# A change to a kernel

A Trainium2 kernel in raw Bass. Each change is traced through the code before it is run; then its result is given, and at the end why.

## The inputs

From the reference program:

~~~python
kernel_name = 'mk_sandwich_d1_jaxref_r4_c83c6a'
~~~

The reference program's inputs, by name, type and shape:

~~~text
L0_attn_x: float32 [1, 4096, 512]
L0_attn_A_log: float32 [512, 16]
L0_attn_D_skip: float32 [512]
L0_attn_W_x: float32 [512, 96]
L0_attn_W_dt: float32 [64, 512]
L0_attn_b_dt: float32 [512]
L0_ffn_gate_w: float32 [512, 8]
L0_ffn_w1: float32 [8, 512, 2048]
L0_ffn_b1: float32 [8, 2048]
L0_ffn_w2: float32 [8, 2048, 512]
L0_ffn_b2: float32 [8, 512]
L0_ffn_wd: float32 [8, 512, 32]
L0_ffn_wu: float32 [8, 32, 512]
L0_ffn_sw1: float32 [512, 2048]
L0_ffn_sb1: float32 [2048]
L0_ffn_sw2: float32 [2048, 512]
L0_ffn_sb2: float32 [512]
L0_ffn_swd: float32 [512, 32]
L0_ffn_swu: float32 [32, 512]
~~~

## The kernel

This version passes the check below. Parts that the changes do not touch are left out, as marked.

~~~python
from contextlib import ExitStack
import concourse.bass as bass
from concourse import mybir
F32 = mybir.dt.float32
F32R = mybir.dt.float32r
I32 = mybir.dt.int32
ALU = mybir.AluOpType
ACT = mybir.ActivationFunctionType
AXX = mybir.AxisListType.X
P = 128
T, D = 4096, 512
NS, RANK = 16, 64
DT = D // P
CH = 512
CT = CH // P
NCH = T // CH
NT = T // P
E, K = 8, 2
CAP = int(T * 1.25 / E)
SLOTS = K * CAP
FF, LR = 4 * D, 32
FC = FF // P
# ... lines 23 to 30 left out
def in_pairs(eng, body, first, last, peel=1):
# ... lines 32 to 34 left out
    with eng.Fori(first + peel, last) as i:
# ... lines 36 to 41 left out
def staged(eng, *stages):
# ... lines 43 to 48 left out
    for c in range(NCH, NCH + max(lag for lag, _ in stages)):
# ... lines 50 to 52 left out
def prepare(nc, sem, const, x, A_log, D_skip, W_x, W_dt, b_dt, dt_d, dtx_d, bc_d, skip_d):
    ident, A_neg, eps = const["ident"], const["A_neg"], const["eps"]
    NX = RANK + 2 * NS
    with ExitStack() as ctx:
        def sb(name, shape, dt=F32):
            return ctx.enter_context(nc.sbuf_tensor(name, shape, dt))
        def two(name, shape):
            return [sb(f"{name}{q}", shape) for q in range(2)]
        wx = sb("wx", [P, DT, NX])
        wdt = sb("wdt", [RANK, D])
        bdt = sb("bdt", [P, DT])
        alog = sb("alog", [P, DT, NS])
        dbc = sb("dbc", [P, D])
        xin, xn, xnT = two("xin", [P, CT, D]), two("xn", [P, CT, D]), two("xnT", [P, DT, CH])
        st, mv = two("st", [P, CT, 6]), two("mv", [P, CT, 2])
        sd, rstd, nmr = two("sd", [P, CT]), two("rstd", [P, CT]), two("nmr", [P, CT])
        xpT = two("xpT", [NX, CH])
        au = two("au", [P, DT, CH])
        w1 = two("w1", [P, DT, CH])
        lg = two("lg", [P, DT, CH])
        rz = two("rz", [P, DT, CH])
        dx = two("dx", [P, DT, CH])
        sk = two("sk", [P, CT, D])
        psT = [ctx.enter_context(nc.psum_tensor(f"a_psT{q}", [P, CH], F32)) for q in range(2)]
        psX = ctx.enter_context(nc.psum_tensor("a_psX", [P, CH], F32))
        psZ = ctx.enter_context(nc.psum_tensor("a_psZ", [P, DT, CH], F32))
# ... lines 79 to 87 left out
        g_sp, g_pool, g_dve = (sem(f"a_gate_{n}") for n in ("sp", "pool", "dve"))
# ... lines 89 to 92 left out
        def _(sp):
# ... lines 94 to 116 left out
        def _(pool):
            nc.gpsimd.memset(ident[:, :], 0.0).then_inc(s_ident0, 1)
            nc.gpsimd.memset(eps[:, :], EPS).then_inc(s_eps, 1)
            pool.wait_ge(s_ident0, 1)
            nc.gpsimd.affine_select(out=ident[:, :], in_=ident[:, :], compare_op=ALU.not_equal, fill=1.0,
# ... lines 122 to 129 left out
            def rest(i, q):
                c = i * 2 + q
                pool.wait_ge(s_d, c + 1)
                nc.gpsimd.tensor_tensor(au[q][:, :, :], au[q][:, :, :], w1[q][:, :, :], ALU.subtract).then_inc(s_n, 1)
# ... lines 134 to 138 left out
        def _(act):
# ... lines 140 to 159 left out
            def project(i, q):
# ... lines 161 to 164 left out
                nc.scalar.copy(xpT[q][:, :], psX[0:NX, :]).then_inc(s_xpT, 1)
# ... lines 166 to 180 left out
        def _(dve):
# ... lines 182 to 233 left out
        def _(pe):
            pe.wait_ge(s_ident, 1)
            pe.wait_ge(s_w, 64)
            def body(i, q):
                c = i * 2 + q
                pe.wait_ge(s_xn, (c + 1) * CT)
                for d in range(DT):
                    after(pe, s_xnT, c * DT + d - 1)
                    for t in range(CT):
                        last = nc.tensor.transpose(psT[d % 2][:, t * P:(t + 1) * P],
                                                   xn[q][:, t, d * P:(d + 1) * P], ident[:, :])
                    last.then_inc(s_xT, 1)
                after(pe, s_xpT, c)
                for d in range(DT):
                    pe.wait_ge(s_xnT, c * DT + d + 1)
                    last = nc.tensor.matmul(psX[0:NX, :], wx[:, d, :], xnT[q][:, d, :],
                                            start=(d == 0), stop=(d == DT - 1))
                last.then_inc(s_xp, 1)
                pe.wait_ge(s_xpT, c + 1)
                after(pe, s_rz, c * DT)
                for d in range(DT):
                    last = nc.tensor.matmul(psZ[:, d, :], wdt[:, d * P:(d + 1) * P], xpT[q][0:RANK, :],
                                            start=True, stop=True)
                last.then_inc(s_z, 1)
            staged(pe, (1, body))
def scan(nc, sem, const, x, dt_d, dtx_d, bc_d, skip_d, x1_d):
    ident, A_neg, eps, mv1 = const["ident"], const["A_neg"], const["eps"], const["mv_x1"]
    NU = NS * DT
    NU_, NH_, NP_ = 3, 6, 6
    with ExitStack() as ctx:
        def sb(name, shape, dt=F32):
            return ctx.enter_context(nc.sbuf_tensor(name, shape, dt))
        def two(name, shape):
            return [sb(f"{name}{q}", shape) for q in range(2)]
        dts, dtx = two("dts", [P, DT, CH]), two("dtxs", [P, DT, CH])
        Bs = two("Bs", [NS, CH])
        Cb = two("Cb", [P, NS, CH])
        skp, xr = two("skp", [P, CT, D]), two("xr", [P, CT, D])
# ... lines 272 to 276 left out
        ys = sb("ys", [P, CT, D])
        yo = two("yo", [P, CT, D])
# ... lines 279 to 283 left out
        psY = [ctx.enter_context(nc.psum_tensor(f"b_psY{t}", [P, D], F32)) for t in range(CT)]
# ... lines 285 to 295 left out
        def _(sp):
            def load(i, q):
# ... lines 298 to 307 left out
                rows = bass.ds(c * CH, CH)
                sp.dma_start(skp[q][:, :, :], skip_d[rows, :].rearrange("(t p) d -> p t d", p=P))\
                    .then_inc(s_pl[q], 16)
                sp.dma_start(xr[q][:, :, :], x[rows, :].rearrange("(t p) d -> p t d", p=P)).then_inc(s_pl[q], 16)
# ... lines 312 to 322 left out
        def _(act):
# ... lines 324 to 328 left out
            def keep(c, k):
                act.wait_ge(s_h, c * NU + k + 1)
                nc.scalar.copy(carry[:, k:k + 1], h[(k % NH_)][:, CH - 1:CH]).then_inc(s_ca, 1)
# ... lines 332 to 358 left out
        def _(dve):
# ... lines 360 to 377 left out
            def take(c, q):
# ... lines 379 to 381 left out
                for t in range(CT):
                    nc.vector.tensor_tensor(ys[:, t, :], psY[t][:, :], skp[q][:, t, :], ALU.add).then_inc(s_ys, 1)
# ... lines 384 to 442 left out
            stats_x1(NCH - 1, 1)
            aggregate_x1(NCH - 1)
        @block.gpsimd
        def _(pool):
            nc.gpsimd.memset(sel[:, :, :], 0.0).then_inc(s_sel0, 1)
            pool.wait_ge(s_sel0, 1)
            nc.gpsimd.affine_select(out=sel[:, :, :], in_=sel[:, :, :], compare_op=ALU.not_equal, fill=1.0,
                                    base=0, pattern=[[-1, NS], [0, P]], channel_multiplier=1).then_inc(s_sel, 1)
            def body(i, q):
                c = i * 2 + q
                pool.wait_ge(s_ld[q], (i + 1) * 64)
                for k in range(NU):
                    g = c * NU + k
                    pool.wait_ge(s_h, g + 1)
                    if k >= NP_:
                        pool.wait_ge(s_y, g - NP_ + 1)
                    else:
                        after(pool, s_y, c * NU)
                    nc.gpsimd.tensor_tensor(pr[k % NP_][:, :], h[k % NH_][:, :], Cb[q][:, k // DT, :], ALU.mult)\
                        .then_inc(s_p, 1)
            in_pairs(pool, body, 0, NCH // 2)
        @block.tensor
        def _(pe):
            pe.wait_ge(s_sel, 1)
            def spread(c, q, n):
                if n >= 2:
                    pe.wait_ge(s_u, c * NU + (n - 1) * DT)
                else:
                    after(pe, s_u, c * NU)
                nc.tensor.matmul(psB[n % 2][:, :], sel[:, n, :], Bs[q][:, :], start=True, stop=True).then_inc(s_bb, 1)
            def body(i, q):
                c = i * 2 + q
                pe.wait_ge(s_ld[q], (i + 1) * 64)
                spread(c, q, 0)
                spread(c, q, 1)
                for k in range(NU):
                    n, d = k // DT, k % DT
                    if k == 0:
                        after(pe, s_ys, c * CT)
                    pe.wait_ge(s_p, c * NU + k + 1)
                    for t in range(CT):
                        last = nc.tensor.matmul(psY[t][:, d * P:(d + 1) * P], pr[k % NP_][:, t * P:(t + 1) * P],
                                                ident[:, :], start=(k == 0), stop=(k == NU - 1),
                                                skip_group_check=True)
                    last.then_inc(s_y, 1)
                    if d == DT - 1 and n + 2 < NS:
                        spread(c, q, n + 2)
            in_pairs(pe, body, 0, NCH // 2)
J = FC + 1
BT = 4
SB = T // (BT * P)
# ... lines 494 to 499 stand in the diff
PICKED = 4 + 6 * K
LEAD, TRAIL = 3, 2
def experts(nc, sem, const, w, x1_d, xt_d, sh_d, y_d):
    ident, eps, mv1 = const["ident"], const["eps"], const["mv_x1"]
    wgt, row_g = const["wgt"], const["row_g"]
    with ExitStack() as ctx:
        def sb(name, shape, dt=F32, where=ctx):
            return where.enter_context(nc.sbuf_tensor(name, shape, dt))
# ... lines 508 to 514 stand in the diff
        hl = [sb(f"hl{q}", [P, 512], F32R) for q in range(2)]
        raw = [sb(f"raw{q}", [P, 512]) for q in range(RING)]
        xrow = [sb(f"xrow{q}", [P, D]) for q in range(2)]
        yst = [sb(f"yst{q}", [P, D]) for q in range(2)]
        b2bc = sb("b2bc", [P, D])
        lg = sb("lg", [P, NT, E])
        b1T = sb("b1T", [P, (E + 1) * FC])
        b1e = sb("b1e", [P, FC])
        graw = sb("graw", [P, DT, E])
        rs1, nm1 = sb("rs1", [P, NT]), sb("nm1", [P, NT])
        slot_tok = sb("slot_tok", [P, E * ST])
        idx = sb("idx", [P, ST], I32)
        rt = ExitStack()
        OH = sb("OH", [P, K, NT, E], F32, rt)
        RA = sb("RA", [P, K, NT, E], F32, rt)
        RB = sb("RB", [P, K, NT, E], F32, rt)
        U, ones = sb("U", [P, P], F32, rt), sb("ones", [P, P], F32, rt)
        m8, r8, w8 = sb("m8", [P, NT], F32, rt), sb("r8", [P, NT], F32, rt), sb("w8", [P, E], F32, rt)
        mx, pos = sb("mx", [P, K, NT], F32, rt), sb("pos", [P, K, NT], F32, rt)
        tok, tok_f = sb("tok", [P, NT], I32, rt), sb("tok_f", [P, NT], F32, rt)
        count_i = RA[:, :, :, :].rearrange("p k t e -> p (k t e)").bitcast(I32)[:, 0:P]
        count_f = U
        late = RB[:, 1, :, :].rearrange("p t e -> p (t e)").bitcast(I32)
        row_i = late[:, 0:K * NT].rearrange("p (k t) -> p k t", k=K)
        hl_i = late[:, K * NT:3 * K * NT].rearrange("p (h k t) -> p h k t", h=2, k=K)
        hl_f = RA[:, :, :, :].rearrange("p k t e -> p (k t e)")[:, 0:2 * K * NT]\
            .rearrange("p (h k t) -> p h k t", h=2, k=K)
        rt.close()
        X.append((sb("Xch", [P, DT, 256], F32R), sb("Xcl", [P, DT, 256], F32R)))
        low1 = [xrow[0][:, k * P:(k + 1) * P] for k in range(HOT)]
        high1 = [xrow[1][:, k * P:k * P + E * ST] for k in range(HOT)]
        psH = [ctx.enter_context(nc.psum_tensor(f"c_psH{q}", [P, 512], F32)) for q in range(2)]
        psT = [ctx.enter_context(nc.psum_tensor(f"c_psT{q}", [P, DT, P], F32)) for q in range(2)]
        psY = [ctx.enter_context(nc.psum_tensor(f"c_psY{t}", [P, D], F32)) for t in range(BT)]
        s_raw = [sem(f"c_raw{q}") for q in range(RING)]
        s_xrow = [sem(f"c_xrow{q}") for q in range(2)]
        s_xg = [sem(f"c_gathered{q}") for q in range(2)]
        s_xts = [sem(f"c_xt_stored{q}") for q in range(2)]
        s_yst = [sem(f"c_y_stored{q}") for q in range(2)]
        s_whi, s_wlo, s_pad, s_gin, s_ghi, s_glo = (
            sem(f"c_{n}") for n in ("weights_hi", "weights_lo", "pad", "gate_in", "gate_hi", "gate_lo"))
        s_bin, s_bt, s_b1, s_b2, s_sd, s_rs, s_nm = (
            sem(f"c_{n}") for n in ("b1_in", "b1_turned", "b1", "b2", "std", "rstd", "nmr"))
        s_norm, s_T, s_xhi, s_xlo = (sem(f"c_{n}") for n in ("normed", "turned", "x_hi", "x_lo"))
        s_mm1, s_gelu, s_hhi, s_hlo, s_mm2, s_yev = (
            sem(f"c_{n}") for n in ("hidden", "gelu", "h_hi", "h_lo", "mm2", "y_out"))
        s_lT, s_lP, s_lg = (sem(f"c_{n}") for n in ("logits_T", "logits_turned", "logits"))
        s_rc, s_v, s_ex, s_cum, s_rows, s_low, s_high, s_add, s_idx = (
            sem(f"c_{n}") for n in ("router_consts", "router_step", "router_exp", "cumulated",
                                    "rows", "low_one_hot", "high_one_hot", "slots_added", "expert_slots"))
        s_cf, s_st = sem("c_counts"), sem("c_slot_tokens")
        s_b1e = sem("c_b1_expert")
        g_sp, g_pool, g_pe, g_act, g_dve = (sem(f"c_gate_{n}") for n in ("sp", "pool", "pe", "act", "dve"))
        block = ctx.enter_context(nc.Block("experts"))
        def shared(b):
            return dict(B=b, t0=b * BT, th=b * (BT // 2), n=BT, gathered=False)
        def expert(e, k):
            o, n = EB[k]
            return dict(B=e * 3 + SB + k, t0=e * ST + NT + o, th=e * (ST // 2) + (NT + o) // 2, n=n,
                        gathered=True)
        X_OF = (2, 0, 1)
        def piece(wset, w_):
            W1, W2, WD, WU = wset
            r = raw[w_ % RING]
# ... lines 579 to 594 stand in the diff
            def at(a):
                return a[bass.ds(e, 1), :, :].rearrange("o r c -> (o r) c")
            return at(w["w1"]), at(w["w2"]), at(w["wd"]), at(w["wu"])
        SHARED_W = (w["sw1"], w["sw2"], w["swd"], w["swu"])
        y_v = y_d.rearrange("(e j p) d -> e p j d", e=E, j=ST)
        @block.sync
        def _(sp):
# ... lines 602 to 608 stand in the diff
                    load_chunk(s, wset, j)
            def row_in(b, t):
                at, q = shared(b), t % 2
                pass_gate(sp, s_T, at["t0"] + t - 1, g_sp)
                pass_gate(sp, s_xts[q], (at["th"] + t // 2) * 16, g_sp)
                sp.dma_start(xrow[q][:, :], x1_d[bass.ds(b * (BT * P) + t * P, P), :]).then_inc(s_xrow[q], 16)
            def row_out(b, t):
                q = t % 2
                pass_gate(sp, s_norm, b * BT + t + 1, g_sp)
                sp.dma_start(xt_d[bass.ds(b * (BT * P) + t * P, P), :], xrow[q][:, :]).then_inc(s_xts[q], 16)
            def rows(b):
                for t in range(BT):
                    row_in(b, t)
                    row_out(b, t)
            def store(at, dest):
                for t in range(at["n"]):
                    pass_gate(sp, s_yev, at["t0"] + t + 1, g_sp)
                    sp.dma_start(dest(t), yst[t % 2][:, :]).then_inc(s_yst[t % 2], 16)
            def store_shared(b):
                store(shared(b), lambda t: sh_d[bass.ds(b * (BT * P) + t * P, P), :])
            def store_expert(e, k):
                store(expert(e, k), lambda t: y_v[bass.ds(e, 1), :, EB[k][0] + t, :].rearrange("o p d -> (o p) d"))
            def bias2(e, at):
                pass_gate(sp, s_yev, at["t0"], g_sp)
                sp.dma_start(b2bc[:, :], w["b2"][bass.ds(e, 1), :].rearrange("o d -> (o d)").partition_broadcast(P))\
                    .then_inc(s_b2, 16)
            sp.dma_start(raw[0][:, 0:P], w["b1"].rearrange("e (c p) -> (e c) p", p=P)).then_inc(s_bin, 16)
            sp.dma_start(raw[1][0:FC, 0:P], w["sb1"].rearrange("(c p) -> c p", p=P)).then_inc(s_bin, 16)
            sp.dma_start(b2bc[:, :], w["sb2"].partition_broadcast(P)).then_inc(s_b2, 16)
            sp.dma_start(graw[:, :, :], w["gate"].rearrange("(a p) e -> p a e", p=P)).then_inc(s_gin, 16)
            rows(0)
            sp.wait_ge(s_bt, 2)
            for j in range(J):
                load_chunk(0, SHARED_W, j)
                if j - 2 in FRONT:
                    row_in(1, FRONT.index(j - 2))
                if j - 4 in FRONT:
                    row_out(1, FRONT.index(j - 4))
            row_out(1, BT - 1)
            with sp.Fori(1, SB - 1) as b:
                store_shared(b - 1)
                rows(b + 1)
            store_shared(SB - 2)
            load_pieces(1, weights_of(0))
            store_shared(SB - 1)
            bias2(0, expert(0, 0))
            store_expert(0, 0)
            store_expert(0, 1)
            def steady(e):
                load_pieces(e + 1, weights_of(e))
                store_expert(e - 1, 2)
                bias2(e, expert(e, 0))
                store_expert(e, 0)
                store_expert(e, 1)
            with sp.Fori(1, E) as e:
                steady(e)
            store_expert(E - 1, 2)
            for q in range(2):
                sp.wait_ge(s_yst[q], (NT + E * ST) // 2 * 16)
                sp.wait_ge(s_xts[q], NT // 2 * 16)
# ... lines 669 to 676 stand in the diff
            def convert_chunk(s, j, old=None):
                for w_ in pieces_of(j):
                    convert(s, w_, None if old is None else old["B"] * J + j + 1)
            def normalise(b, t):
                at = shared(b)
                pass_gate(act, s_xrow[t % 2], (at["th"] + t // 2 + 1) * 16, g_act)
                col = b * BT + t
                nc.scalar.activation(xrow[t % 2][:, :], xrow[t % 2][:, :], ACT.Identity,
                                     bias=nm1[:, bass.ds(col, 1)], scale=rs1[:, bass.ds(col, 1)]).then_inc(s_norm, 1)
            def x_hi(at, xb, used, t):
                act.wait_ge(s_T, at["t0"] + t + 1)
                if used is not None:
                    after(act, s_mm1, used)
                nc.scalar.copy(X[xb][0][:, :, t * P:(t + 1) * P], psT[t % 2][:, :, :]).then_inc(s_xhi, 1)
            def run(at, b1, logits=False, nxt=None, wset=None, lead=False, extra=None):
                G, n = at["B"] * J, at["n"]
                for j in range(J):
                    if lead and j + LEAD < J:
                        convert_chunk(0, j + LEAD)
                    if nxt and nxt[3] and j + 1 in FRONT:
                        nxt[3](FRONT.index(j + 1))
# ... lines 698 to 706 stand in the diff
                        nc.scalar.activation(h32[:, 0:n * P], psH[j % 2][:, 0:n * P], ACT.Gelu,
                                             bias=b1[:, j - 1:j]).then_inc(s_gelu, 1)
                    if nxt and j - 1 in FRONT and FRONT.index(j - 1) < nxt[0]["n"]:
                        x_hi(*nxt[:3], FRONT.index(j - 1))
                    if extra and j in extra:
                        extra[j]()
                    if wset is not None and j >= TRAIL:
                        convert_chunk(wset, j - TRAIL, at)
                if wset is not None:
                    for j in range(J - TRAIL, J):
                        convert_chunk(wset, j, at)
# ... lines 718 to 724 stand in the diff
                x_hi(shared(0), 0, None, t)
            act.wait_ge(s_bt, 1)
            nc.scalar.copy(b1T[:, 0:E * FC], psH[0][:, 0:E * FC]).then_inc(s_b1, 1)
            act.wait_ge(s_bt, 2)
            nc.scalar.copy(b1T[:, E * FC:], psH[1][:, 0:FC]).then_inc(s_b1, 1)
            act.wait_ge(s_b1, 2)
            for j in range(LEAD):
                convert_chunk(0, j)
            def shared_block(b, q, **more):
                run(shared(b), b1T[:, E * FC:], logits=True,
                    nxt=(shared(b + 1), 1 - q, b * J, lambda t: normalise(b + 1, t)), **more)
            shared_block(0, 0, lead=True)
            with act.Fori(0, SB // 2 - 1) as i:
                shared_block(i * 2 + 1, 1)
                shared_block(i * 2 + 2, 0)
            def exponentials():
                act.wait_ge(s_v, 2)
                nc.scalar.activation(lg[:, :, :], lg[:, :, :], ACT.Exp).then_inc(s_ex, 1)
            run(shared(SB - 1), b1T[:, E * FC:], logits=True, wset=1, extra={2: exponentials})
            for t in range(EB[0][1]):
                x_hi(expert(0, 0), X_OF[0], None, t)
            def expert_blocks(e, last=False):
                def nxt(e_, k):
                    return (expert(e_, k), X_OF[k], (expert(e_, k)["B"] - 2) * J, None)
                pass_gate(act, s_gelu, expert(e, 0)["B"] * J, g_act)
                nc.scalar.copy(b1e[:, :], b1T[:, bass.ds(e * FC, FC)]).then_inc(s_b1e, 1)
                act.wait_ge(s_b1e, e + 1)
                run(expert(e, 0), b1e, nxt=nxt(e, 1))
                run(expert(e, 1), b1e, nxt=nxt(e, 2))
                if last:
                    run(expert(e, 2), b1e)
                else:
                    run(expert(e, 2), b1e, nxt=nxt(e + 1, 0), wset=e + 2)
            with act.Fori(0, E - 1) as e:
                expert_blocks(e)
            expert_blocks(E - 1, last=True)
        @block.gpsimd
# ... lines 762 to 768 stand in the diff
                at = expert(e, k)
                pass_gate(pool, s_T, at["t0"] + t - 1, g_pool)
                nc.gpsimd.indirect_dma_start(
                    out=xrow[t % 2][:, :], out_offset=None, in_=xt_d[:, :],
                    in_offset=bass.IndirectOffsetOnAxis(ap=idx[:, EB[k][0] + t:EB[k][0] + t + 1], axis=0),
                    bounds_check=T - 1).then_inc(s_xg[t % 2], 16)
            def slots(e):
                pass_gate(pool, s_idx, e + 1, g_pool)
            nc.gpsimd.memzero(L1h[:, :, :]).then_inc(s_pad, 1)
            nc.gpsimd.memzero(L1l[:, :, :]).then_inc(s_pad, 1)
            nc.gpsimd.memset(U[:, :], 1.0).then_inc(s_rc, 1)
            nc.gpsimd.memset(ones[:, :], 1.0).then_inc(s_rc, 1)
            nc.gpsimd.iota(tok[:, :], [[P, NT]], base=0, channel_multiplier=1).then_inc(s_rc, 1)
            nc.gpsimd.iota(count_i, [[1, P]], base=0, channel_multiplier=0).then_inc(s_rc, 1)
            for e in range(E):
                nc.gpsimd.memset(w8[:, e:e + 1], float(E - e)).then_inc(s_rc, 1)
            pool.wait_ge(s_rc, 4 + E)
# ... lines 786 to 792 stand in the diff
            for j in range(J):
                lows(1, j)
            for q in range(2):
                pool.wait_ge(s_xts[q], NT // 2 * 16)
            slots(0)
            for t in range(EB[0][1]):
                gather(0, 0, t)
            def steady(e, last=False):
                for k in (1, 2):
                    for t in range(EB[k][1]):
                        gather(e, k, t)
                if last:
                    return
                slots(e + 1)
                for t in range(EB[0][1]):
                    gather(e + 1, 0, t)
                for j in range(J):
                    lows(e + 2, j)
            with pool.Fori(0, E - 1) as e:
                steady(e)
            steady(E - 1, last=True)
        @block.vector
        def _(dve):
            def x_lo(at, xb, t):
                dve.wait_ge(s_xhi, at["t0"] + t + 1)
                cols = slice(t * P, (t + 1) * P)
                nc.vector.tensor_tensor(X[xb][1][:, :, cols], psT[t % 2][:, :, :], X[xb][0][:, :, cols].bitcast(F32),
                                        ALU.subtract).then_inc(s_xlo, 1)
# ... lines 821 to 834 stand in the diff
                                              psH[0][:, 0:BT * E].rearrange("p (t e) -> p t e", e=E)).then_inc(s_lg, 1)
                    if nxt and j - 1 in FRONT and FRONT.index(j - 1) < nxt[0]["n"]:
                        x_lo(*nxt, FRONT.index(j - 1))
                    if extra and j in extra:
                        for part in extra[j]:
                            part()
                dve.wait_ge(s_mm2, G + J)
                dve.wait_ge(s_b2, bias_count)
                for t in range(n):
                    after(dve, s_yst[t % 2], (at["th"] + t // 2) * 16)
                    nc.vector.tensor_tensor(yst[t % 2][:, :], psY[t][:, :], b2bc[:, :], ALU.add).then_inc(s_yev, 1)
            count = [0]
            def step(ins):
                count[0] += 1
                ins.then_inc(s_v, 1)
                dve.wait_ge(s_v, count[0])
            def over_e(a):
                return a.unsqueeze(2).to_broadcast([P, NT, E])
            v = nc.vector
            w8b = w8[:, :].unsqueeze(1).to_broadcast([P, NT, E])
            def less_max():
                dve.wait_ge(s_lg, SB)
                dve.wait_ge(s_rc, 5 + E)
                v.tensor_copy(tok_f[:, :], tok[:, :]).then_inc(s_cf, 1)
                step(v.tensor_reduce(m8[:, :], lg[:, :, :], AXX, ALU.max))
                step(v.tensor_tensor(lg[:, :, :], lg[:, :, :], over_e(m8[:, :]), ALU.subtract))
            def probabilities():
                dve.wait_ge(s_ex, 1)
                step(v.tensor_reduce(m8[:, :], lg[:, :, :], AXX, ALU.add))
                step(v.reciprocal(r8[:, :], m8[:, :]))
                step(v.tensor_tensor(lg[:, :, :], lg[:, :, :], over_e(r8[:, :]), ALU.mult))
            def pick(k):
                step(v.tensor_reduce(wgt[:, k, :], lg[:, :, :], AXX, ALU.max))
                step(v.tensor_tensor(RB[:, k, :, :], lg[:, :, :], over_e(wgt[:, k, :]), ALU.is_equal))
                step(v.tensor_tensor(RB[:, k, :, :], RB[:, k, :, :], w8b, ALU.mult))
                step(v.tensor_reduce(mx[:, k, :], RB[:, k, :, :], AXX, ALU.max))
                step(v.tensor_tensor(OH[:, k, :, :], RB[:, k, :, :], over_e(mx[:, k, :]), ALU.is_equal))
                if k + 1 < K:
                    step(v.scalar_tensor_tensor(lg[:, :, :], OH[:, k, :, :], -2.0, lg[:, :, :], ALU.mult, ALU.add))
                else:
                    assert count[0] == PICKED
            def totals():
                dve.wait_ge(s_cum, 1)
                v.tensor_copy(count_f[:, :], count_i).then_inc(s_cf, 1)
                dve.wait_ge(s_cf, 2)
                step(v.tensor_copy(RB[:, :, :, :].rearrange("p k t e -> p (k t e)"),
                                   psT[1][:, :, :].rearrange("p a b -> p (a b)")))
            def sums(k):
                for e in range(E):
                    step(v.tensor_tensor_scan(RA[:, k, :, e], ones[:, 0:NT], RB[:, k, :, e], 0.0, ALU.mult, ALU.add))
            def places():
                step(v.tensor_tensor(RA[:, :, :, :], RA[:, :, :, :], RB[:, :, :, :], ALU.subtract))
# ... lines 887 to 940 left out
                1: (less_max,), 4: (probabilities,), 5: (lambda: pick(0),), 6: (lambda: pick(1),),
                9: (totals, lambda: sums(0)), 10: (lambda: sums(1),), 11: (places,), 12: (table_rows,)})
            find_slots()
            for t in range(EB[0][1]):
                x_lo(expert(0, 0), X_OF[0], t)
            def expert_blocks(e, last=False):
                run(expert(e, 0), (e + 2) * 16, nxt=(expert(e, 1), X_OF[1]))
                run(expert(e, 1), (e + 2) * 16, nxt=(expert(e, 2), X_OF[2]))
                if not last:
                    expert_slots(e + 1)
                run(expert(e, 2), (e + 2) * 16, nxt=None if last else (expert(e + 1, 0), X_OF[0]))
            with dve.Fori(0, E - 1) as e:
                expert_blocks(e)
            expert_blocks(E - 1, last=True)
        @block.tensor
        def _(pe):
            def turn(at, t):
                if at["gathered"]:
                    pe.wait_ge(s_xg[t % 2], (at["th"] - NT // 2 + t // 2 + 1) * 16)
                else:
                    pe.wait_ge(s_norm, at["t0"] + t + 1)
                after(pe, s_xlo, at["t0"] + t - 1)
                for d in range(DT):
                    last = nc.tensor.transpose(psT[t % 2][:, d, :], xrow[t % 2][:, d * P:(d + 1) * P], ident[:, :])
                last.then_inc(s_T, 1)
            def products(out, pairs):
                n = 3 * len(pairs)
                i = 0
                for (ah, al), (bh, bl) in pairs:
                    for a, b in ((ah, bh), (ah, bl), (al, bh)):
                        last = nc.tensor.matmul(out, a, b, start=(i == 0), stop=(i == n - 1))
                        i += 1
                return last
            def run(at, xb, s, logits=False, nxt=None, extra=None):
                G, n = at["B"] * J, at["n"]
                Xh, Xl = X[xb]
                cols = slice(0, n * P)
                def up(j):
                    pe.wait_ge(s_wlo, s * PIECES + (4 if j == 0 else 4 + 2 * j))
                    after(pe, s_gelu, G + j - 1 if j >= 2 else G)
                    if j == 0:
                        pe.wait_ge(s_xlo, at["t0"] + n)
                        wh, wl = L1h, L1l
                        if logits:
                            pe.wait_ge(s_glo, 1)
                    else:
                        wh, wl = W1h[:, j - 1, :, :], W1l[:, j - 1, :, :]
                    if logits and j == 2:
                        pe.wait_ge(s_lg, at["B"] + 1)
                    products(psH[j % 2][:, cols], [((wh[:, d, :], wl[:, d, :]), (Xh[:, d, cols], Xl[:, d, cols]))
                                                   for d in range(DT)]).then_inc(s_mm1, 1)
                def down(j):
# ... lines 993 to 1005 stand in the diff
                    if j + 1 < J:
                        up(j + 1)
                    if logits and j == 0:
# ... lines 1009 to 1015 stand in the diff
                        turn(nxt, t)
                    if extra and j in extra:
                        extra[j]()
                    down(j)
            for t in range(BT):
                turn(shared(0), t)
            pe.wait_ge(s_bin, 32)
            nc.tensor.transpose(psH[0][:, 0:P], raw[0][:, 0:P], ident[:, :]).then_inc(s_bt, 1)
            nc.tensor.transpose(psH[1][:, 0:FC], raw[1][0:FC, 0:P], ident[0:FC, 0:FC]).then_inc(s_bt, 1)
            pe.wait_ge(s_b1, 2)
            def shared_block(b, q):
                run(shared(b), q, 0, logits=True, nxt=shared(b + 1))
            shared_block(0, 0)
            with pe.Fori(0, SB // 2 - 1) as i:
                shared_block(i * 2 + 1, 1)
                shared_block(i * 2 + 2, 0)
            def cumulate():
                pe.wait_ge(s_v, PICKED)
                pe.wait_ge(s_rc, 5 + E)
                flat = OH[:, :, :, :].rearrange("p k t e -> p (k t e)")
                nc.tensor.matmul(psT[0][:, :, :].rearrange("p a b -> p (a b)"), U[:, :], flat, start=True, stop=True)
                nc.tensor.matmul(psT[1][:, :, :].rearrange("p a b -> p (a b)"), ones[:, :], flat,
                                 start=True, stop=True).then_inc(s_cum, 1)
            run(shared(SB - 1), 1, 0, logits=True, extra={8: cumulate})
            for g in range(K * NT):
                pe.wait_ge(s_low, g + 1)
                pe.wait_ge(s_high, g + 1)
                nc.tensor.matmul(psT[0][:, 0, 0:E * ST], low1[g % HOT], high1[g % HOT],
                                 start=(g == 0), stop=(g == K * NT - 1)).then_inc(s_add, 1)
            for t in range(EB[0][1]):
                turn(expert(0, 0), t)
            def expert_blocks(e, last=False):
                run(expert(e, 0), X_OF[0], e + 1, nxt=expert(e, 1))
                run(expert(e, 1), X_OF[1], e + 1, nxt=expert(e, 2))
                run(expert(e, 2), X_OF[2], e + 1, nxt=None if last else expert(e + 1, 0))
            with pe.Fori(0, E - 1) as e:
                expert_blocks(e)
            expert_blocks(E - 1, last=True)
def combine(nc, sem, const, x1_d, sh_d, y_d, out):
    wgt, row_g, eps = const["wgt"], const["row_g"], const["eps"]
    N, G = 6, 2
    NG = NT // G
    with ExitStack() as ctx:
        def ring(name, *shape):
            return [ctx.enter_context(nc.sbuf_tensor(f"d_{name}{q}", [P, G, *shape], F32)) for q in range(N)]
        y0, y1, shr, x1r = ring("y0", D), ring("y1", D), ring("sh", D), ring("x1", D)
        st, mv, sd, rs, nm = ring("st", 6), ring("mv", 2), ring("sd"), ring("rs"), ring("nm")
        s_g0, s_g1, s_l, s_o = ([sem(f"d_{n}{q}") for q in range(N)]
                                for n in ("first_gathered", "second_gathered", "loaded", "stored"))
        s_a, s_b, s_c, s_st, s_mv, s_sd, s_rs, s_nm, s_n, s_x = (
            sem(f"d_{n}") for n in ("w0y0", "w1y1", "sum", "stats", "meanvar", "std", "rstd", "nmr", "normed", "x2"))
        block = ctx.enter_context(nc.Block("combine"))
        @block.sync
        def _(sp):
            def rows(a, g):
                return a[g * G * P:(g + 1) * G * P, :].rearrange("(t p) d -> p t d", p=P)
            def store(g):
                sp.wait_ge(s_x, (g + 1) * G)
                sp.dma_start(rows(out, g), y0[g % N][:, :, :]).then_inc(s_o[g % N], 16)
            for g in range(NG):
                q = g % N
                after(sp, s_x, (g - N + 1) * G)
                sp.dma_start(shr[q][:, :, :], rows(sh_d, g)).then_inc(s_l[q], 16)
                sp.dma_start(x1r[q][:, :, :], rows(x1_d, g)).then_inc(s_l[q], 16)
# ... lines 1080 to 1086 left out
        def _(pool):
            for g in range(NG):
                q = g % N
                after(pool, s_o[q], g // N * 16)
                for k, (dst, s_g) in enumerate(((y0, s_g0), (y1, s_g1))):
                    for t in range(G):
                        nc.gpsimd.indirect_dma_start(
                            out=dst[q][:, t, :], out_offset=None, in_=y_d[:, :],
                            in_offset=bass.IndirectOffsetOnAxis(ap=row_g[:, k, g * G + t:g * G + t + 1], axis=0),
                            bounds_check=E * SLOTS - 1).then_inc(s_g[q], 16)
        @block.scalar
        def _(act):
            def weigh(g):
                q = g % N
                act.wait_ge(s_g0[q], (g // N + 1) * G * 16)
                for t in range(G):
                    nc.scalar.mul(y0[q][:, t, :], y0[q][:, t, :], wgt[:, 0, g * G + t:g * G + t + 1]).then_inc(s_a, 1)
            def norm(g):
                q = g % N
                act.wait_ge(s_mv, (g + 1) * G)
                nc.scalar.activation(sd[q][:, :], mv[q][:, :, 1], ACT.Sqrt, bias=eps[:, :]).then_inc(s_sd, 1)
                act.wait_ge(s_nm, g + 1)
                for t in range(G):
# ... lines 1110 to 1117 left out
        def _(dve):
            v = nc.vector
            def add(g):
                q = g % N
                dve.wait_ge(s_g1[q], (g // N + 1) * G * 16)
                for t in range(G):
                    dve.wait_ge(s_a, g * G + t + 1)
                    v.scalar_tensor_tensor(y0[q][:, t, :], y1[q][:, t, :], wgt[:, 1, g * G + t:g * G + t + 1],
                                           y0[q][:, t, :], ALU.mult, ALU.add).then_inc(s_b, 1)
                dve.wait_ge(s_l[q], (g // N + 1) * 32)
                for t in range(G):
                    dve.wait_ge(s_b, g * G + t + 1)
                    v.scalar_tensor_tensor(y0[q][:, t, :], shr[q][:, t, :], 0.2, y0[q][:, t, :], ALU.mult, ALU.add)\
                        .then_inc(s_c, 1)
                for t in range(G):
                    dve.wait_ge(s_c, g * G + t + 1)
                    v.bn_stats(st[q][:, t, :], y0[q][:, t, :]).then_inc(s_st, 1)
                for t in range(G):
                    dve.wait_ge(s_st, g * G + t + 1)
# ... lines 1137 to 1144 left out
            def residual(g):
                q = g % N
                for t in range(G):
                    dve.wait_ge(s_n, g * G + t + 1)
# ... lines 1149 to 1162 left out
def program(nc, a, out):
    with ExitStack() as ctx:
        def sem(name):
            return ctx.enter_context(nc.semaphore(name))
# ... lines 1167 to 1169 left out
        bc_d, skip_d = dram("bc_d", (2 * NS, T)), dram("skip_d", (T, D))
        x1_d, xt_d, sh_d = dram("x1_d", (T, D)), dram("xt_d", (T, D)), dram("sh_d", (T, D))
        y_d = dram("y_d", (E * SLOTS, D))
        const = {n: ctx.enter_context(nc.sbuf_tensor(n, s, d)) for n, s, d in (
            ("ident", [P, P], F32), ("eps", [P, 1], F32), ("mv_x1", [P, NT, 2], F32),
            ("wgt", [P, K, NT], F32), ("row_g", [P, K, NT], I32))}
        with nc.sbuf_tensor("A_neg", [P, DT, NS], F32) as const["A_neg"]:
# ... lines 1177 to 1181 left out
def kernel(**inputs):
# ... lines 1183 to 1187 left out
    arrays["x"] = arrays["x"].reshape(T, D)
    arrays = {f"in_{short}": v for short, v in arrays.items()}
    aps = {n[3:]: nc.dram_tensor(n, v.shape, F32, kind="ExternalInput").ap() for n, v in arrays.items()}
    out = nc.dram_tensor("out", (T, D), F32, kind="ExternalOutput").ap()
    program(nc, aps, out)
    r = run_bass_kernel_spmd(nc, [arrays], core_ids=[0])
    return r.results[0]["out"].reshape(1, T, D)
~~~

## The check

Each version is built for the chip and then run in the instruction-level simulator with its race detector on. The run must end, and the outputs must be finite and agree with the reference within bounds. A version can fail by a data race, a semaphore race, a deadlock, NaN or inf, wrong values, a read of memory that it has not written, or a refusal by the build. The simulator fills memory that was never written with NaN and refuses most reads of bytes that still belong to an earlier tile.

## Change 1, to the kernel above

~~~diff
--- before.py
+++ after.py
@@ -494,6 +494,7 @@
 ST = SLOTS // P
 EB = ((0, 2), (2, 4), (6, 4))
 PIECES = 4 + 2 * FC
+L3 = 3 * LR
 RING = 4
 FRONT = (2, 6, 10, 14)
 HOT = 4
@@ -508,7 +509,7 @@
         W1h, W1l = sb("W1h", [P, FC, DT, P], F32R), sb("W1l", [P, FC, DT, P], F32R)
         W2h, W2l = sb("W2h", [P, FC, D], F32R), sb("W2l", [P, FC, D], F32R)
         L1h, L1l = sb("L1h", [P, DT, P], F32R), sb("L1l", [P, DT, P], F32R)
-        L2h, L2l = sb("L2h", [LR, D], F32R), sb("L2l", [LR, D], F32R)
+        L2 = sb("L2", [L3, D], F32R)
         X = [(sb(f"X{n}h", [P, DT, r], F32R), sb(f"X{n}l", [P, DT, r], F32R)) for n, r in (("a", 512), ("b", 512))]
         h32 = sb("h32", [P, 512])
         hh = [sb(f"hh{q}", [P, 512], F32R) for q in range(2)]
@@ -579,16 +580,18 @@
             if w_ < 2:
                 a = slice(2 * w_, 2 * w_ + 2)
                 v = r[:, 0:2 * LR].rearrange("p (a n) -> p a n", a=2)
-                return WD.rearrange("(a p) n -> p a n", p=P)[:, a, :], v, L1h[:, a, 0:LR], L1l[:, a, 0:LR]
+                hi, lo = (m[:, a, 0:L3].rearrange("p a (g n) -> p a g n", g=3) for m in (L1h, L1l))
+                return (WD.rearrange("(a p) n -> p a n", p=P)[:, a, :], v, hi, lo,
+                        v.unsqueeze(2).to_broadcast([P, 2, 3, LR]))
             if w_ < 4:
                 a = slice((w_ - 2) * 256, (w_ - 1) * 256)
-                return WU[:, a], r[0:LR, 0:256], L2h[:, a], L2l[:, a]
+                return WU[:, a], r[0:L3, 0:256], L2[:, a], L2[LR:2 * LR, a], r[0:L3, 0:256]
             j = (w_ - 4) // 2
             if w_ % 2 == 0:
                 v = r[:, :].rearrange("p (a n) -> p a n", a=DT)
                 return (W1.rearrange("(a p) f -> p a f", p=P)[:, :, j * P:(j + 1) * P], v,
-                        W1h[:, j, :, :], W1l[:, j, :, :])
-            return W2[j * P:(j + 1) * P, :], r[:, :], W2h[:, j, :], W2l[:, j, :]
+                        W1h[:, j, :, :], W1l[:, j, :, :], v)
+            return W2[j * P:(j + 1) * P, :], r[:, :], W2h[:, j, :], W2l[:, j, :], r[:, :]
         def pieces_of(j):
             return range(0, 4) if j == 0 else range(2 + 2 * j, 4 + 2 * j)
         def weights_of(e):
@@ -602,7 +605,11 @@
             def load_chunk(s, wset, j):
                 for w_ in pieces_of(j):
                     pass_gate(sp, s_wlo, s * PIECES + w_ - RING + 1, g_sp)
-                    src, view, _, _ = piece(wset, w_)
+                    src, view = piece(wset, w_)[:2]
+                    if w_ in (2, 3):
+                        for g in range(2):
+                            sp.dma_start(view[g * LR:(g + 1) * LR, :], src).then_inc(s_raw[w_ % RING], 16)
+                        view = view[2 * LR:L3, :]
                     sp.dma_start(view, src).then_inc(s_raw[w_ % RING], 16)
             def load_pieces(s, wset):
                 for j in range(J):
@@ -669,8 +676,8 @@
         @block.scalar
         def _(act):
             def convert(s, w_, used=None):
-                _, view, hi, _ = piece(SHARED_W, w_)
-                act.wait_ge(s_raw[w_ % RING], (s * (PIECES // RING) + w_ // RING + 1) * 16)
+                _, _, hi, _, view = piece(SHARED_W, w_)
+                act.wait_ge(s_raw[w_ % RING], (s * (PIECES // RING) + w_ // RING + 1 + (2 * s + 2) * (w_ % RING > 1)) * 16)
                 if used is not None:
                     act.wait_ge(s_mm2, used)
                 nc.scalar.copy(hi, view).then_inc(s_whi, 1)
@@ -698,9 +705,9 @@
                     act.wait_ge(s_mm1, G + j + 1)
                     after(act, s_hlo, G + j)
                     if j == 0:
-                        nc.scalar.activation(h32[0:LR, 0:n * P], psH[0][0:LR, 0:n * P], ACT.Gelu).then_inc(s_gelu, 1)
+                        nc.scalar.activation(h32[0:L3, 0:n * P], psH[0][0:L3, 0:n * P], ACT.Gelu).then_inc(s_gelu, 1)
                         if logits:
-                            nc.scalar.copy(h32[LR:LR + E, :], psH[0][LR:LR + E, :]).then_inc(s_lT, 1)
+                            nc.scalar.copy(h32[L3:L3 + E, :], psH[0][L3:L3 + E, :]).then_inc(s_lT, 1)
                     else:
                         if logits and j == 1:
                             act.wait_ge(s_lP, at["B"] + 1)
@@ -718,7 +725,7 @@
             nc.scalar.activation(rs1[:, :], mv1[:, :, 1], ACT.Sqrt, bias=eps[:, :]).then_inc(s_sd, 1)
             act.wait_ge(s_pad, 2)
             act.wait_ge(s_gin, 16)
-            nc.scalar.copy(L1h[:, :, LR:LR + E], graw[:, :, :]).then_inc(s_ghi, 1)
+            nc.scalar.copy(L1h[:, :, L3:L3 + E], graw[:, :, :]).then_inc(s_ghi, 1)
             act.wait_ge(s_nm, 1)
             for t in range(BT):
                 normalise(0, t)
@@ -762,7 +769,9 @@
         def _(pool):
             def lows(s, j):
                 for w_ in pieces_of(j):
-                    _, view, hi, lo = piece(SHARED_W, w_)
+                    _, _, hi, lo, view = piece(SHARED_W, w_)
+                    if w_ in (2, 3):
+                        hi, view = lo, view[LR:2 * LR, :]
                     pool.wait_ge(s_whi, s * PIECES + w_ + 1)
                     nc.gpsimd.tensor_tensor(lo, view, hi.bitcast(F32), ALU.subtract).then_inc(s_wlo, 1)
             def gather(e, k, t):
@@ -786,7 +795,7 @@
             nc.gpsimd.affine_select(out=U[:, :], in_=U[:, :], compare_op=ALU.is_gt, fill=0.0,
                                     base=0, pattern=[[1, P]], channel_multiplier=-1).then_inc(s_rc, 1)
             pool.wait_ge(s_ghi, 1)
-            nc.gpsimd.tensor_tensor(L1l[:, :, LR:LR + E], graw[:, :, :], L1h[:, :, LR:LR + E].bitcast(F32),
+            nc.gpsimd.tensor_tensor(L1l[:, :, L3:L3 + E], graw[:, :, :], L1h[:, :, L3:L3 + E].bitcast(F32),
                                     ALU.subtract).then_inc(s_glo, 1)
             for j in range(J):
                 lows(0, j)
@@ -821,14 +830,21 @@
             def run(at, bias_count, logits=False, nxt=None, extra=None):
                 G, n = at["B"] * J, at["n"]
                 for j in range(J):
-                    rows = LR if j == 0 else P
-                    a = (slice(0, rows), slice(0, n * P))
+                    a = (slice(0, P), slice(0, n * P))
                     after(dve, s_mm2, G + j - 1 if j >= 2 else G)
                     dve.wait_ge(s_gelu, G + j + 1)
-                    nc.vector.tensor_copy(hh[j % 2][a], h32[a]).then_inc(s_hhi, 1)
-                    dve.wait_ge(s_hhi, G + j + 1)
-                    nc.vector.tensor_tensor(hl[j % 2][a], h32[a], hh[j % 2][a].bitcast(F32), ALU.subtract)\
-                        .then_inc(s_hlo, 1)
+                    if j == 0:
+                        two, third = ((slice(*r), a[1]) for r in ((0, 2 * LR), (2 * LR, L3)))
+                        nc.vector.tensor_copy(hh[0][two], h32[two])
+                        nc.vector.tensor_copy(hl[0][third], h32[third]).then_inc(s_hhi, 1)
+                        dve.wait_ge(s_hhi, G + 1)
+                        nc.vector.tensor_tensor(hh[0][third], h32[third], hl[0][third].bitcast(F32), ALU.subtract)\
+                            .then_inc(s_hlo, 1)
+                    else:
+                        nc.vector.tensor_copy(hh[j % 2][a], h32[a]).then_inc(s_hhi, 1)
+                        dve.wait_ge(s_hhi, G + j + 1)
+                        nc.vector.tensor_tensor(hl[j % 2][a], h32[a], hh[j % 2][a].bitcast(F32), ALU.subtract)\
+                            .then_inc(s_hlo, 1)
                     if logits and j == 0:
                         dve.wait_ge(s_lP, at["B"] + 1)
                         nc.vector.tensor_copy(lg[:, bass.ds(at["B"] * BT, BT), :],
@@ -993,13 +1009,15 @@
                     if j == 0:
                         after(pe, s_yev, at["t0"])
                     pe.wait_ge(s_hlo, G + j + 1)
-                    rows = LR if j == 0 else P
-                    wh, wl = (L2h, L2l) if j == 0 else (W2h[:, j - 1, :], W2l[:, j - 1, :])
                     for t in range(n):
                         c = slice(t * P, (t + 1) * P)
+                        if j == 0:
+                            last = nc.tensor.matmul(psY[t][:, :], hh[0][0:L3, c], L2[:, :], start=True, stop=False)
+                            continue
+                        wh, wl = W2h[:, j - 1, :], W2l[:, j - 1, :]
                         for i, (a, b) in enumerate(((hh, wh), (hh, wl), (hl, wh))):
-                            last = nc.tensor.matmul(psY[t][:, :], a[j % 2][0:rows, c], b[0:rows, :],
-                                                    start=(j == 0 and i == 0), stop=(j == J - 1 and i == 2))
+                            last = nc.tensor.matmul(psY[t][:, :], a[j % 2][:, c], b,
+                                                    start=False, stop=(j == J - 1 and i == 2))
                     last.then_inc(s_mm2, 1)
                 up(0)
                 for j in range(J):
@@ -1009,7 +1027,7 @@
                         pass_gate(pe, s_lT, at["B"] + 1, g_pe)
                         for t in range(BT):
                             last = nc.tensor.transpose(psH[0][:, t * E:(t + 1) * E],
-                                                       h32[LR:LR + E, t * P:(t + 1) * P], ident[LR:LR + E, LR:LR + E])
+                                                       h32[L3:L3 + E, t * P:(t + 1) * P], ident[L3:L3 + E, L3:L3 + E])
                         last.then_inc(s_lP, 1)
                     if nxt and j in FRONT and FRONT.index(j) < nxt["n"]:
                         t = FRONT.index(j)
~~~

### Trace

1. The hunks, in order.
- `L3 = 3 * LR` = 96.
- `L2h`, `L2l` [32, 512] become one `L2` [96, 512] F32R.
- `piece`: for w_ 0, 1, `hi` and `lo` cover `0:L3` as [P, 2, 3, 32], with a broadcast view as fifth item; for w_ 2, 3 the view is `r[0:L3, 0:256]`, hi is `L2[:, a]`, lo is `L2[LR:2 * LR, a]`.
- `load_chunk`: pieces 2 and 3 take three DMAs each, on `s_raw[2]` and `s_raw[3]`.
- `convert`: new `s_raw` count, source is the fifth item.
- ScalarE, j = 0: Gelu on partitions 0:96, logits copy on 96:104.
- Gate hi goes to `L1h[:, :, 96:104]`.
- `lows`: pieces 2 and 3 subtract in place on `L2[32:64]`.
- Gate lo goes to `L1l[:, :, 96:104]`.
- VectorE, j = 0: two copies and a subtract on `hh[0]`, `hl[0]`.
- `down(0)`: one matmul per t over 96 partitions.
- Logits transpose reads `h32[96:104]` with `ident[96:104, 96:104]`.

2. Does the `s_raw` count match the DMAs? PIECES = 36, RING = 4, so each slot takes 9 pieces per set. Slots 2 and 3 gain two DMAs per set, 11 in all. Set 0, w_ = 2: wait (0 + 0 + 1 + 2) × 16 = 48, three DMAs. Set 0, w_ = 6: (1 + 1 + 2) × 16 = 64, the fourth DMA. Set 0, w_ = 35: (8 + 1 + 2) × 16 = 176, eleven. Set 1, w_ = 2: (9 + 1 + 4) × 16 = 224 = (11 + 3) × 16. Set 8, w_ = 34: (72 + 9 + 18) × 16 = 99 × 16, and 8 × 11 + 11 = 99. Slots 0 and 1 add zero. Every count agrees.

3. Can a later DMA fill an earlier wait? The Trainium skill, DMA: Bandwidth & Descriptors, warns that two DMAs in flight on one semaphore make partial counts meaningless. The wait of 48 covers all three, which write the disjoint partitions 0:32, 32:64 and 64:96. The next DMA on that slot, w_ = 6, sits behind `pass_gate(sp, s_wlo, s * PIECES + w_ - RING + 1, g_sp)` = 3, the subtract of piece 2, which itself follows `s_whi` 3 and hence the wait of 48.

4. The expression `(w_ % RING > 1)` is a Python bool, since `w_` comes from `pieces_of`. `s` is a loop value in `wset=e + 2`, so `(2 * s + 2)` is multiplied by True or False. The same wait already multiplies `s` by a constant; how the builder treats a bool factor is not printed, and no finding rests on it.

5. Is the arithmetic kept? `L1h[:, a, 0:96]` holds WD hi three times and `L1l` WD lo three times, so `psH[0]` partitions 0:32, 32:64, 64:96 hold the same hidden values, and so does `h32` after Gelu. `hh[0][0:64]` gets hi twice. `hl[0][64:96]` gets hi, and `hh[0][64:96]` = `h32` − hi = lo. `L2` after `nc.scalar.copy(hi, view)` is (hi, hi, hi); `lows` sets `hi, view = lo, view[LR:2 * LR, :]` and writes raw − hi = lo on 32:64. The contraction is hi·hi + hi·lo + lo·hi, the three products of the old loop.

6. Column layout of `L1h`: pieces write 0:96, the gate 96:104, `memzero` covers 104:128, all under 128. Order of first writes: `act.wait_ge(s_pad, 2)` precedes the gate copy and every `convert`. On GpSimd, `pool.wait_ge(s_ghi, 1)` follows that copy, so both `memzero` instructions are complete before `L1l` is written. Both `graw` and the columns are disjoint from later set reloads, so the gate survives as before.

7. In-place subtract on `L2[32:64]`. Writer: ScalarE, `s_whi`; `pool.wait_ge(s_whi, s * PIECES + w_ + 1)` orders the read. Its inputs `raw[32:64]` and `L2[32:64]` and the output all start at partition 32 and span 32 partitions, all in SBUF. Reader: `down(0)`, after `up(0)` has passed `pe.wait_ge(s_wlo, s * PIECES + 4)`, which counts pieces 0 to 3. Next overwrite: `act.wait_ge(s_mm2, used)` with `used` = B·J + 1, the `down(0)` of the last block of the old set; earlier blocks count lower on `s_mm2`. For set 0 nothing has read `L2` yet. The overwrite also follows the old in-place write, because that `down(0)` did.

8. The added copy `tensor_copy(hh[0][two], h32[two])` has no increment. Its reader is the matmul behind `pe.wait_ge(s_hlo, G + 1)`, and ScalarE overwrites `h32` behind `after(act, s_hlo, G + j)`, for j = 1 the same G + 1. The increment hangs on the subtract, two instructions later on VectorE. The Trainium skill, PSUM — Partial Sum Buffer, states that the VectorE queue is strict FIFO and that an increment attached to an engine instruction fires on its completion. The neighbours touch other bytes: `hl[0][64:96]` and `hh[0][64:96]`. The one same-engine read-after-write, `hl[0][third]`, is closed by `dve.wait_ge(s_hhi, G + 1)`. `s_hhi` and `s_hlo` still rise once per j.

9. Overwrite of `hh[0]`, `hl[0]` at j = 0. The last reader is `down(16)` of the previous block, since 16 % 2 = 0; `after(dve, s_mm2, G)` covers it. At j = 2, `s_mm2` ≥ G + 1 covers `down(0)`. `hl[0][64:96]` is written before its read, and the subtract has both SBUF inputs at partition 64, one quadrant.

10. PSUM flags. For each t, `psY[t]` [128, 512] fp32 is one bank; j = 0 has `start=True`, j = 1 to 16 `start=False`, the final one `stop=True`. `last` is set before `continue`, so `s_mm2` still rises once per j. The removed block held no waits. Operands `hh[0][0:96, c]` and `L2[0:96, :]` are both F32R and start at partition 0.

11. Logits at partition 96. `products` writes all 128 partitions of `psH[0]`, so 96:104 is written. The ScalarE copy starts at 96 on both sides. The transpose takes `h32[96:104]` and `ident[96:104, 96:104]`, both from partition 96, output from 0. The Trainium skill, TensorE: Matmul & The Clock Gate, lists 0, 32, 64 and 96 as row positions that must match the operands' start; its remark on an unsupported quadrant 3 concerns a column group. Ordering: `pass_gate(pe, s_lT, at["B"] + 1, g_pe)` follows the copy, which comes after Gelu on ScalarE's FIFO queue. `act.wait_ge(s_lP, at["B"] + 1)` holds the j = 1 write of `h32`. VectorE's reads of 0:96 are disjoint from 96:104.

12. Space: two 2048-byte tensors become one, so SBUF shrinks by 2 KiB per partition. The broadcast view is four-dimensional with a zero step on a source only, and its shape [P, 2, 3, 32] equals that of `hi` and `lo`.

13. No fault was found in counts, ordering or arithmetic. The riskiest new access is the unsignalled copy into `hh[0][0:64]`, closed by `pe.wait_ge(s_hlo, G + j + 1)` through VectorE's queue order. Next is the transpose from partition 96, where a refusal at build remains possible but is not shown by any printed line. The version is expected to pass.

Verdict before the run: it passes the check (chance of passing: 76 in 100).

### Result

The version failed with a data race.

~~~text
RaceCondition: Serialization hazard (Pool instruction with Q7 core 2 reading SBUF partitions 32-47 then Pool instruction with Q7 core 0 reading SBUF partitions 32-47): the earlier instruction is Pool instruction #588 and engine Pool is only synchronized with Pool instructions through #584 when the current instruction issues; two Q7 cores both reading, or both writing, the same 16 SBUF partitions at the same time can corrupt data and hang the Pool engine (seen on trn2 hardware). Make the Pool engine wait for the earlier instruction's completion before it issues the current one.
Earlier instruction:
I-10250 :  PL TensorTensor wait:S[c_weights_hi]>=2 out=[dt.float32r@L1l_set+256:[[512, 128], [128, 2], [1, 96]]] in=[dt.float32@raw1_set:[[512, 128], [32, 2], [0, 3], [1, 32]], dt.float32@L1h_set+256:[[512, 128], [128, 2], [1, 96]]] op=AluOpType.subtract  update:S[c_weights_lo]++1
Current instruction:
I-10252 :  PL TensorTensor wait:S[c_weights_hi]>=3 out=[dt.float32r@L2_set+16384:[[512, 32], [1, 256]]] in=[dt.float32@raw2_set+16384:[[512, 32], [1, 256]], dt.float32@L2_set+16384:[[512, 32], [1, 256]]] op=AluOpType.subtract  update:S[c_weights_lo]++1
~~~

## Trying a fix

The message names two consecutive Pool subtracts in `lows`. I-10250 (#588) is piece 1, on 128 partitions from 0; its Q7 core 2 reads 32-47. I-10252 is piece 2, whose operands start at partition 32, so its core 0 reads 32-47. Its only wait, `c_weights_hi` >= 3, says nothing of #588; Pool is synchronized only through #584. The line `hi, view = lo, view[LR:2 * LR, :]` set this off: formerly pieces 2 and 3 started at 0. The same slip returns between pieces 3 and 4: cores 0 and 1 serve 32-63, then cores 2 and 3. Both changes of start need completion first. `s_wlo` counts completed subtracts, so `s * PIECES + w_` suffices before pieces 2 and 4; pieces 2 and 3 share their mapping.

~~~diff
--- before.py
+++ after.py
@@ -773,4 +773,6 @@
                     if w_ in (2, 3):
                         hi, view = lo, view[LR:2 * LR, :]
+                    if w_ in (2, 4):
+                        pool.wait_ge(s_wlo, s * PIECES + w_)
                     pool.wait_ge(s_whi, s * PIECES + w_ + 1)
                     nc.gpsimd.tensor_tensor(lo, view, hi.bitcast(F32), ALU.subtract).then_inc(s_wlo, 1)
~~~

Before piece 2 the wait counts pieces 0 and 1 of the set, before piece 4 also 2 and 3, so no two cores share partitions 32-63 unfinished. Only Pool raises `s_wlo`, and every counted subtract is issued earlier, so no deadlock or uncounted increment arises; `s` is already used this way in the next wait. No space is added. The remaining risk is a fault hidden behind this one, such as the transpose from partition 96, which weighs moderately. Chance of passing: 82 in 100.

The patched version failed with a data race.

~~~text
RaceCondition: Serialization hazard (Pool instruction with Q7 core 2 reading SBUF partitions 32-47 then Pool instruction with Q7 core 0 reading SBUF partitions 32-47): the earlier instruction completes at semaphore $171 >= 96 and engine Pool has only waited for $171 >= 80 when the current instruction issues; two Q7 cores both reading, or both writing, the same 16 SBUF partitions at the same time can corrupt data and hang the Pool engine (seen on trn2 hardware). Make the Pool engine wait for the earlier instruction's completion before it issues the current one.
Earlier instruction:
[cut]
~~~

### A second try, on top of the first

The first hazard no longer shows; another now does, of the same kind, which the patch fell short of. The message is cut before its instructions, but its counts move by 16, so semaphore $171 is likely one of `s_xg`. Each expert's 2 + 4 + 4 gathers put five on each `s_xg`, hence 80; the first gather of expert 1 brings 96. In `steady`, `gather(e + 1, 0, t)` reads `idx` on 128 partitions, core 2 serving 32-47, and `lows(e + 2, j)` follows; its piece 2 starts at partition 32, so core 0 reads 32-47. `s_wlo` says nothing of gathers. Pool must wait for both semaphores at `(expert(e + 1, 0)["th"] - NT // 2 + 1) * 16`, PE's own count in `turn`, 96 at e = 0. `lows(1, j)` precedes every gather.

~~~diff
--- before.py
+++ after.py
@@ -818,4 +818,6 @@
                 for t in range(EB[0][1]):
                     gather(e + 1, 0, t)
+                for q in range(2):
+                    pool.wait_ge(s_xg[q], (expert(e + 1, 0)["th"] - NT // 2 + 1) * 16)
                 for j in range(J):
                     lows(e + 2, j)
~~~

All gathers issued so far are counted, one per semaphore in block 0 of expert e + 1, so both waits cover every earlier gather before `lows(e + 2, j)`. The gathers are already issued and need no later Pool subtract, so no deadlock should follow; later gathers are issued after the waits, so no uncounted increment races. Space is unchanged. The risk left is a misread of the cut message, or a third fault in the expert part. Chance of passing: 83 in 100.

The patched version passed the check.

The run confirms both waits together, not on a chip; no run tested the `s_xg` hunk alone. They cure the order and keep the stacked `L2`. Given up: overlap between subtracts at pieces 2 and 4, and between gathers and `lows(e + 2, j)`, where pieces 0 and 1 wait unnecessarily. The first try's "suffices before pieces 2 and 4" and "no two cores share partitions 32-63 unfinished" were false: gathers remained uncounted.

## Why change 1 failed

The rule, from the message, concerns partitions, not tensors: two Q7 cores must not both read, or both write, the same 16 at once. Cores are counted from the operand's start partition. Starting at 0 protected the old subtracts: one core kept each partition. A gather counts as an earlier reader too, until its DMA count is reached. The second message is cut, so that its earlier reader was a gather is inferred from the counts, and the run that passed agrees.

On trn2 such overlap has been seen to corrupt data and hang the engine; whether cores meet depends on timing.

The trace in hindsight. Step 7 went wrong. It recorded that the operands "all start at partition 32 and span 32 partitions, all in SBUF", then checked only the writer, reader and overwriter of `L2`. It assumed that a Pool instruction could move from partition 0 to 32 without meeting its neighbours on the same engine.

With this rule, the printed `lows` loop, the slices in `piece`, `gather` and the calls in `steady` were enough to find both faults. Step 8 examined neighbours on VectorE; on GpSimd, step 6 ordered only the writes of `L1l`, and no step compared consecutive subtracts, or the gathers with the `lows(e + 2, j)` that follows them.

Step 13's "No fault was found in counts, ordering or arithmetic" is false for ordering. The counts in step 2 (48, 64, 176, 224, 99 × 16) recount correctly. Step 13 also named the wrong riskiest access: the unsignalled copy into `hh[0][0:64]` and the transpose from partition 96 both remain in the patched version, which passed the check. The failing accesses were Pool reads at partition 32.

To carry over. When a change moves a GpSimd instruction's operands to another start partition, check whether an earlier or later GpSimd instruction, a gather included, reads or writes those partitions from a different start, in any tensor, and whether a wait on its completion lies between them.
